# A change to a kernel

A Trainium2 kernel in raw Bass. Each change is traced through the code before it is run; then its result is given, and at the end why.

## The inputs

From the reference program:

~~~python
kernel_name = 'mk_adj_resnorm_d4_adj_r2_8dc669'
~~~

The reference program's inputs, by name, type and shape:

~~~text
x: float32 [32, 256, 256]
adj: float32 [32, 256, 256]
nodemask: bool [32, 256]
L0_gnn_W: float32 [256, 512]
L1_gnn_W1: float32 [256, 256]
L1_gnn_b1: float32 [256]
L1_gnn_W2: float32 [256, 256]
L1_gnn_b2: float32 [256]
L1_gnn_W3: float32 [256, 256]
L1_gnn_b3: float32 [256]
L2_gnn_W_qkv: float32 [256, 1536]
L2_gnn_W_out: float32 [512, 256]
L2_gnn_b_out: float32 [256]
L3_gnn_W_qk: float32 [128, 256]
L3_gnn_W_v: float32 [256, 256]
~~~

## The kernel

This version passes the check below. Parts that the changes do not touch are left out, as marked.

~~~python
from contextlib import ExitStack
import numpy as np
import concourse.bass as bass
from concourse import mybir
F32 = mybir.dt.float32
F32R = mybir.dt.float32r
ALU = mybir.AluOpType
ACT = mybir.ActivationFunctionType
AX = mybir.AxisListType
def graph_blocks_kernel(nc, x_d, adj_d, nodemask, xT_d, adjT_d, w0_d, w123_d, L1_b1, L1_b2, L1_b3, wqkv_d, wout_d,
                        L2_bout, w3_d, out):
    G, N, F = out.shape
    P = 128
    NT = N // P
# ... lines 15 to 23 left out
    BIG = 2.0 ** 100
    L3C = 2 * D + F
    HALF = 16
    assert (N, F, PAIRS, G % 2) == (256, 256, 4, 0)
    out_d = out.rearrange("g (n p) f -> g p n f", p=P)
    ctx = ExitStack()
    with ctx:
        def sb(name, shape, dt=F32):
            return ctx.enter_context(nc.sbuf_tensor(name, shape, dt))
        def sem(name):
            return ctx.enter_context(nc.semaphore(name))
        def sems(name, n=2):
            return [sem(f"{name}_{i}") for i in range(n)]
        w123_raw = sb("w123_raw", [P, 3, FT, F])
        work = sb("work", [P, 2, 2 * NT * 2 * N])
# ... lines 39 to 44 left out
        one = sb("one", [1, 1])
# ... lines 46 to 52 left out
        mask_all_u8 = sb("mask_all_u8", [G, N], nodemask.dtype)
        mask_all = sb("mask_all", [G, N])
        mask_col = sb("mask_col", [P, NT, G])
        big_col = sb("big_col", [P, NT, G])
        mask_row = sb("mask_row", [P, 2, N], nodemask.dtype)
        x_sb = sb("x_sb", [P, 2, NT, F])
        adj_sb = sb("adj_sb", [P, 2, NT, N])
        xT_sb = sb("xT_sb", [P, 2, FT, N])
        adjT_sb = sb("adjT_sb", [P, 2, NT, N])
        exp_adj = sb("exp_adj", [P, NT, N])
        adj_junk = sb("adj_junk", [P, NT, N])
        deg = sb("deg", [P, NT])
        rdeg = sb("rdeg", [P, NT])
        extra = sb("extra", [P, 2, NT, N])
        minus_big = sb("minus_big", [P, 2, NT, N])
        sb("space_0", [P, HALF])
        adjT = [sb(f"adjT_{s}", [P, ADJS, NT, N], F32R) for s in "hl"]
        sb("space_1", [P, HALF])
        fT = [sb(f"fT_{s}", [P, FT, N], F32R) for s in "hl"]
# ... lines 72 to 76 left out
        hid = sb("hid", [P, FT, N])
        hidT = [sb(f"hidT_{s}", [P, FT, N], F32R) for s in "hl"]
# ... lines 79 to 81 left out
        x2T = [sb(f"x2T_{s}", [P, FT, N], F32R) for s in "hl"]
        v_sb = sb("v_sb", [P, NT, INNER])
        w0_raw = v_sb
        qkT = [sb(f"qkT_{s}", [P, 2, 2, N + HALF], F32R)[:, :, :, 0:N] for s in "hl"]
        prob = work[:, 0].rearrange("p (a i h j) -> p a i h j", a=2, i=NT, h=2)
        shift = sb("shift", [P, 2, 2, NT])
        psum_exp = sb("psum_exp", [P, 2, 2, NT])
        rsum = sb("rsum", [P, 2, 2, NT])
        probT = work[:, 1].rearrange("p (a h j i) -> p a h j i", a=2, h=2, j=NT)
        sb("space_2", [P, HALF // 2])
        oT = [sb(f"oT_{s}", [P, PAIRS, N], F32R) for s in "hl"]
        x3_pre = sb("x3_pre", [P, NT, F])
        x3 = sb("x3", [P, NT, F])
        x3T = [sb(f"x3T_{s}", [P, FT, N], F32R) for s in "hl"]
        qkv3 = sb("qkv3", [P, NT, L3C])
        w3_raw = qkv3
        k3 = sb("k3", [P, NT, 2, D], F32R)
        gate_junk = sb("gate_junk", [P, NT, 2, D])
        minus_gate = sb("minus_gate", [P, NT])
# ... lines 101 to 108 stand in the diff
        wout_raw = y_sb.rearrange("p b t f -> p (b t) f")
        early_sup, early_hidT = ([o[:, 2 * i:2 * i + 2] for o in oT] for i in range(2))
        def fT_of(g):
            return x3T if g == 1 else fT
        def sup_of(g):
            return early_sup if g == 1 else sup
        def hid_of(g):
            return x3_pre if g == 1 else hid
        def hidT_of(g):
            return early_hidT if g == 1 else hidT
        bn = sb("bn", [P, 4, NT, 6])
        mv = sb("mv", [P, 4, NT, 2])
        rstd = sb("rstd", [P, 4, NT])
        minus_mean = sb("minus_mean", [P, 2, NT])
        centre = sb("centre", [P, 2, NT])
        psum = ctx.enter_context(nc.psum_tensor("psum", [P, 8, 512], F32))
# ... lines 125 to 130 left out
        Y = 4
        X3T = 4
        PROJ3 = 0
        ADJK = 4
        GATE_ROW = 5
        GATE_COL = 5
        SUP = (5, 4, 1)
        HID = (1, 5)
        QK = (3, 6, 1, 0)
        SCORES = (2, 6, 4, 0)
        PROBT = ((6, 1), (7, 6), (2, 3), (5, 0))
        PV = (6, 7, 1, 0)
        MASK = 0
        def bank(n):
# ... lines 145 to 150 stand in the diff
        (dma_mask, dma_w3, dma_wqkv, dma_wout, dma_biases) = (
# ... lines 152 to 157 stand in the diff
        act_x3, act_y = sem("act_x3"), sem("act_y")
        (pe_mask, pe_w0, pe_w3, pe_xT, pe_adjT, pe_sup0, pe_self, pe_agg, pe_gcn, pe_x2T, pe_v,
         pe_qk, pe_scores, pe_probT, pe_pv, pe_y, pe_x3T, pe_proj3, pe_adjk, pe_gate_row, pe_gate_col) = (
            sem(n) for n in ("pe_mask", "pe_w0", "pe_w3", "pe_xT", "pe_adjT", "pe_sup0", "pe_self", "pe_agg",
                             "pe_gcn", "pe_x2T", "pe_v", "pe_qk", "pe_scores", "pe_probT", "pe_pv",
                             "pe_y", "pe_x3T", "pe_proj3", "pe_adjk", "pe_gate_row", "pe_gate_col"))
        pe_sup, pe_hid = sems("pe_sup", 3), sems("pe_hid")
        (act_w, act_mask, act_mask_fp, act_xT, act_adjT, act_deg, act_exp_adj, act_minus_big, act_sup0, act_self,
         act_x1_hi, act_x2T, act_v, act_qk, act_exp, act_probT, act_oT, act_x3T, act_qkv3, act_gate_exp,
         act_gate_col) = (
            sem(n) for n in ("act_w", "act_mask", "act_mask_fp", "act_xT", "act_adjT", "act_deg", "act_exp_adj",
                             "act_minus_big", "act_sup0", "act_self", "act_x1_hi", "act_x2T", "act_v", "act_qk",
                             "act_exp", "act_probT", "act_oT", "act_x3T", "act_qkv3", "act_gate_exp",
                             "act_gate_col"))
        act_sup, act_hid, act_hid_hi = sems("act_sup", 3), sems("act_hid"), sems("act_hid_hi")
        (dve_w, dve_xT, dve_adjT, dve_deg, dve_rdeg, dve_adj_sum, dve_extra, dve_sup0, dve_agg, dve_x1_pre,
         dve_x1_b3, dve_x1_lo, dve_x2_pre, dve_x2_bout, dve_x2T, dve_qk, dve_scores, dve_rsum, dve_prob, dve_oT,
         dve_x3_pre, dve_x3T, dve_k3_hi, dve_k3, dve_gate,
         dve_gate_shift, dve_gate_rsum, dve_gate_prob, dve_x4_pre, dve_y) = (
            sem(n) for n in ("dve_w", "dve_xT", "dve_adjT", "dve_deg", "dve_rdeg", "dve_adj_sum", "dve_extra",
                             "dve_sup0", "dve_agg", "dve_x1_pre", "dve_x1_b3", "dve_x1_lo", "dve_x2_pre",
                             "dve_x2_bout", "dve_x2T", "dve_qk", "dve_scores", "dve_rsum", "dve_prob", "dve_oT",
                             "dve_x3_pre", "dve_x3T", "dve_k3_hi", "dve_k3", "dve_gate", "dve_gate_shift",
                             "dve_gate_rsum", "dve_gate_prob", "dve_x4_pre", "dve_y"))
        dve_sup, dve_hid, dve_x = sems("dve_sup", 3), sems("dve_hid"), sems("dve_x", 3)
        dve_bn, dve_mv = sems("dve_bn", 4), sems("dve_mv", 4)
        def once(g):
            return min(g + 1, G)
# ... lines 186 to 189 left out
        def live(g):
            return 0 <= g < G
        def loaded(g):
            return 16 * (g // 2 + 1)
        def x3_done(eng, g):
            if g < ACT_X3:
                reuse(eng, act_x3, once(g))
            else:
                eng.wait_ge(dve_x[2], g - ACT_X3 + 1)
        def y_done(eng, g):
            if g < ACT_Y:
                reuse(eng, act_y, once(g))
            else:
                eng.wait_ge(dve_y, g - ACT_Y + 1)
        def reuse(eng, semaphore, n):
            if n > 0:
                eng.wait_ge(semaphore, n)
# ... lines 207 to 212 stand in the diff
        def _(sp):
            def fetch(dst, src, g, semaphore):
                sp.dma_start(dst[:, g % 2], src[bass.ds(g, 1)].rearrange("g p n f -> (g p) n f")) \
                    .then_inc(semaphore[g % 2], 16)
            def load_x(g):
                fetch(xT_sb, xT_d, g, dma_xT)
            def load_adjT(g):
                fetch(adjT_sb, adjT_d, g, dma_adjT)
            def load_adj(g):
                fetch(adj_sb, adj_d, g, dma_adj)
            def load_nodes(g):
                fetch(x_sb, x_d, g, dma_x)
                sp.dma_start(mask_row[:, g % 2], nodemask[bass.ds(g, 1)].broadcast_to([P, N])) \
                    .then_inc(dma_mask_row[g % 2], 16)
            def load_rest(g):
                load_adjT(g)
                load_adj(g)
                load_nodes(g)
            def load(g):
                reuse(sp, dve_x1_pre, once(g - 2))
                reuse(sp, dve_adjT, once(g - 2))
                reuse(sp, dve_xT, once(g - 2))
                reuse(sp, dve_adj_sum, once(g - 2))
                reuse(sp, act_deg, once(g - 2))
                reuse(sp, dve_extra, once(g - 2))
# ... lines 238 to 243 stand in the diff
                sp.dma_start(out_d[bass.ds(g, 1)].rearrange("g p n f -> (g p) n f"), y_sb[:, b]) \
                    .then_inc(dma_out[b], 16)
            sp.dma_start(mask_all_u8[:, :], nodemask).then_inc(dma_mask, 16)
            load_x(0)
            def load_w0(half):
                sp.dma_start(w0_raw[:, :, (1 - half) * F:(2 - half) * F], w0_d[half]).then_inc(dma_w0[half], 16)
            def load_w123(i):
                sp.dma_start(w123_raw[:, i], w123_d[i]).then_inc(dma_w123[i], 16)
            load_w0(0)
            load_w0(1)
            load_adjT(0)
            load_x(1)
            load_adj(0)
# ... lines 257 to 259 left out
            load_w123(1)
            load_w123(2)
            sp.dma_start(b1_col[:, :], L1_b1.rearrange("(k p) -> p k", p=P), allow_slow_non_contiguous=True) \
                .then_inc(dma_biases, 16)
            sp.dma_start(b2_col[:, :], L1_b2.rearrange("(k p) -> p k", p=P), allow_slow_non_contiguous=True) \
                .then_inc(dma_biases, 16)
            sp.dma_start(b3_row[:, :], L1_b3.rearrange("(a f) -> a f", a=1).broadcast_to([P, F])) \
                .then_inc(dma_biases, 16)
            sp.dma_start(bout_row[:, :], L2_bout.rearrange("(a f) -> a f", a=1).broadcast_to([P, F])) \
                .then_inc(dma_biases, 16)
            load_adj(1)
            load_nodes(1)
            sp.dma_start(wqkv_raw[:, :, :], wqkv_d).then_inc(dma_wqkv, 16)
# ... lines 273 to 280 stand in the diff
                sp.wait_ge(dma_out[b], 16 * (G // 2))
        @block.gpsimd
        def _(pool):
            nc.gpsimd.memset(one[:, :], 1.0)
            nc.gpsimd.memset(eps[:, :], LN_EPS)
            nc.gpsimd.memset(minus_half[:, :], -0.5).then_inc(pool_const, 1)
            nc.gpsimd.memset(ident[:, :], 0.0).then_inc(pool_ident, 1)
            pool.wait_ge(pool_ident, 1)
            nc.gpsimd.affine_select(out=ident[:, :], in_=ident[:, :], compare_op=ALU.not_equal, fill=1.0,
                                    base=0, pattern=[[-1, P]], channel_multiplier=1).then_inc(pool_ident, 1)
            pool.wait_ge(pool_const, 1)
            def norm_rstd(k, g):
                if not live(g):
# ... lines 294 to 300 left out
                if k >= 2 and g < (ACT_X3, ACT_Y)[k - 2]:
                    nc.gpsimd.tensor_scalar(minus_mean[:, k - 2], mv[:, k, :, 0], -1.0, None, ALU.mult) \
# ... lines 303 to 305 left out
                    nc.gpsimd.tensor_tensor(centre[:, k - 2], minus_mean[:, k - 2], rstd[:, k], ALU.mult) \
# ... lines 307 to 338 left out
        def _(act):
# ... lines 340 to 377 left out
            def degrees(g):
# ... lines 379 to 381 left out
                reuse(act, dve_rdeg, once(g - 1))
# ... lines 383 to 386 left out
            def adj_exp(g):
# ... lines 388 to 390 left out
                reuse(act, dve_extra, once(g - 1))
                nc.scalar.activation(exp_adj[:, :, :], adj_sb[:, g % 2], ACT.Exp, scale=-1.0) \
                    .then_inc(act_exp_adj, 1)
            def mask_bias(g):
# ... lines 395 to 399 left out
                for t in range(NT):
                    last = nc.scalar.activation(minus_big[:, g % 2, t], mask_row[:, g % 2], ACT.Copy,
                                                bias=-BIG, scale=big_col[:, t, g:g + 1])
                last.then_inc(act_minus_big, 1)
            def sup0_hi(g):
# ... lines 405 to 410 left out
                else:
                    reuse(act, pe_gcn, once(g - 1))
                    act.wait_ge(pe_sup0, once(g))
                copy(sup_of(g)[0][:, :, :], halves(bank(SUP0))).then_inc(act_sup0, 1)
            def self_copy(g):
# ... lines 416 to 418 left out
                reuse(act, dve_agg, once(g - 1))
# ... lines 420 to 430 left out
            def hidden(layer, g):
# ... lines 432 to 436 left out
                for h in range(FT):
                    last = nc.scalar.activation(hid_of(g)[:, h], bank(HID[layer])[:, h * N:(h + 1) * N], ACT.Relu,
                                                bias=(b1_col, b2_col)[layer][:, h:h + 1])
# ... lines 440 to 462 left out
            def exps(g, p, i):
# ... lines 464 to 466 left out
                for h in range(2):
                    last = nc.scalar.activation(prob[:, p % 2, i, h], prob[:, p % 2, i, h], ACT.Exp,
                                                bias=shift[:, p % 2, h, i:i + 1], scale=-1.0,
# ... lines 470 to 476 left out
            def out_hi(g, p):
                if not live(g):
                    return
                act.wait_ge(pe_pv, nth(g, p))
                copy(oT[0][:, p], bank(PV[p])[:, 0:N]).then_inc(act_oT, 1)
            def x3_hi(g):
                if not live(g):
                    return
                act.wait_ge(pe_x3T, once(g))
                copy(x3T[0][:, :, :], halves(bank(X3T))).then_inc(act_x3T, 1)
            def tail_qkv(g):
                if not live(g):
                    return
                act.wait_ge(pe_proj3, once(g))
                copy(qkv3[:, :, :], bank2(PROJ3)[:, :, 0:L3C]).then_inc(act_qkv3, 1)
            def gate_exps(g):
# ... lines 493 to 504 stand in the diff
                    return
                act.wait_ge(pool_centre[k - 2], once(g))
                if k == 2:
                    reuse(act, dve_x4_pre, once(g - 1))
                if k == 3:
                    reuse(act, dma_out[g % 2], 16 * (g // 2))
                src, dst = ((x3_pre, x3), (x4_pre, y_sb[:, g % 2]))[k - 2]
                for t in range(NT):
                    last = nc.scalar.activation(dst[:, t], src[:, t], ACT.Identity,
                                                bias=centre[:, k - 2, t:t + 1], scale=rstd[:, k, t:t + 1])
                last.then_inc(act_y if k == 3 else act_x3, 1)
            def slot(s):
                probs_t(s - 3, 2, 0)
                probs_t(s - 3, 2, 1)
                hidden(0, s - 1)
                hidden_hi(0, s - 1)
                probs_t(s - 3, 3, 0)
                probs_t(s - 3, 3, 1)
                out_hi(s - 3, 2)
                x_hi(s)
# ... lines 525 to 534 stand in the diff
                adj_exp(s)
                exps(s - 2, 1, 1)
                mask_bias(s - 1)
                adj_hi(s)
                norm_apply(3, s - 5)
                sup_hi(2, s - 1)
                sup0_hi(s)
# ... lines 542 to 548 stand in the diff
                probs_t(s - 2, 1, 1)
                x2_hi(s - 1)
                norm_apply(2, s - 3)
                exps(s - 2, 2, 0)
                exps(s - 2, 2, 1)
                out_hi(s - 2, 0)
                x3_hi(s - 3)
                x1_hi(s)
                exps(s - 2, 3, 0)
                qk_hi(s - 1, 0)
                exps(s - 2, 3, 1)
                sup_hi(0, s)
                tail_qkv(s - 3)
                out_hi(s - 2, 1)
                qk_hi(s - 1, 1)
            def first_graphs():
# ... lines 565 to 672 left out
                out_hi(1, 0)
                out_hi(1, 1)
                exps(1, 3, 1)
                qk_hi(2, 0)
                tail_qkv(0)
                sup_hi(0, 3)
                qk_hi(2, 1)
                probs_t(1, 2, 0)
                probs_t(1, 2, 1)
                probs_t(1, 3, 0)
                hidden(0, 3)
                probs_t(1, 3, 1)
                x_hi(4)
                hidden_hi(0, 3)
# ... lines 687 to 699 stand in the diff
                adj_exp(4)
                sup_hi(2, 3)
                mask_bias(3)
# ... lines 703 to 709 stand in the diff
                probs_t(2, 1, 0)
                probs_t(2, 1, 1)
                norm_apply(2, 1)
                exps(2, 2, 0)
                exps(2, 2, 1)
                x3_hi(1)
                x1_hi(4)
                out_hi(2, 0)
                out_hi(2, 1)
                exps(2, 3, 0)
                qk_hi(3, 0)
                exps(2, 3, 1)
                sup_hi(0, 4)
                tail_qkv(1)
                qk_hi(3, 1)
            def last_graphs():
# ... lines 726 to 737 left out
                gate_exps(G - 3)
                qk_hi(G - 1, 3)
                probs_t(G - 1, 0, 0)
                gate_column(G - 3)
# ... lines 742 to 759 left out
                gate_exps(G - 2)
                gate_column(G - 2)
                x3_hi(G - 1)
                tail_qkv(G - 1)
                gate_exps(G - 1)
                gate_column(G - 1)
# ... lines 766 to 771 left out
        def _(dve):
            V_ = nc.vector
            def f32(ap):
                return ap.bitcast(F32)
            def lo(dst, src, hi_part):
                return V_.tensor_tensor(dst, src, f32(hi_part), ALU.subtract)
# ... lines 778 to 796 left out
            def norm_sums(k, src):
                for t in range(NT):
                    last = V_.bn_stats(out=bn[:, k, t], in_=src[:, t])
                last.then_inc(dve_bn[k], 1)
            def norm_stats(k, g):
# ... lines 802 to 805 left out
                if k == 1:
                    dve.wait_ge(dve_x2_pre, once(g))
                if k == 2:
                    dve.wait_ge(dve_x3_pre, once(g))
                if k == 3:
                    dve.wait_ge(dve_x4_pre, once(g))
                norm_sums(k, (x1_pre, x2_pre, x3_pre, x4_pre)[k])
            def norm_mean(k, g):
# ... lines 814 to 816 left out
                for t in range(NT):
                    last = V_.bn_aggr(out=mv[:, k, t], in_=bn[:, k, t])
                last.then_inc(dve_mv[k], 1)
            def norm_apply(k, g):
# ... lines 821 to 824 left out
                if k == 2:
                    dve.wait_ge(dve_x4_pre, once(g - 1))
                if k == 3:
                    dve.wait_ge(dma_out[g % 2], 16 * (g // 2))
                for t in range(NT):
                    last = V_.tensor_scalar(dst[:, t], src[:, t], mv[:, k, t, 0:1], rstd[:, k, t:t + 1],
                                            ALU.subtract, ALU.mult)
# ... lines 832 to 842 left out
            def degrees(g):
# ... lines 844 to 846 left out
                V_.tensor_scalar(rdeg[:, :], deg[:, :], DEG_EPS, None, ALU.max).then_inc(dve_deg, 1)
                dve.wait_ge(dve_deg, once(g))
                V_.reciprocal(rdeg[:, :], rdeg[:, :]).then_inc(dve_rdeg, 1)
            def adj_sum(g):
# ... lines 851 to 853 left out
                V_.tensor_tensor(exp_adj[:, :, :], exp_adj[:, :, :], adj_sb[:, g % 2], ALU.add) \
                    .then_inc(dve_adj_sum, 1)
            def adj_extra(g):
# ... lines 857 to 861 left out
                reuse(dve, dve_prob, nth2(g - 2, 3, 1))
                dve.wait_ge(dve_adj_sum, once(g))
                for t in range(NT):
                    last = V_.scalar_tensor_tensor(out=extra[:, g % 2, t], in0=mask_row[:, g % 2],
                                                   scalar=mask_col[:, t, g:g + 1], in1=exp_adj[:, t],
                                                   op0=ALU.mult, op1=ALU.mult)
# ... lines 868 to 873 left out
            def aggregate(g):
# ... lines 875 to 879 left out
                for t in range(NT):
                    last = V_.scalar_tensor_tensor(out=x1_pre[:, t], in0=bank(AGG)[:, t * F:(t + 1) * F],
                                                   scalar=rdeg[:, t:t + 1], in1=self_part[:, t],
                                                   op0=ALU.mult, op1=ALU.add)
                last.then_inc(dve_agg, 1)
            def relu_residual(g):
# ... lines 886 to 889 left out
                V_.scalar_tensor_tensor(out=x1_pre[:, :, :], in0=x1_pre[:, :, :], scalar=0.0, in1=x_sb[:, g % 2],
                                        op0=ALU.max, op1=ALU.add).then_inc(dve_x1_pre, 1)
            def bias_sum(dst, src, row):
                return V_.tensor_tensor(dst, src, row[:, :].unsqueeze(1).broadcast_to([P, NT, F]), ALU.add)
# ... lines 894 to 918 left out
            def gcn_out(g):
# ... lines 920 to 922 left out
                V_.tensor_tensor(x2_pre[:, :, :], halves(bank(GCN)), x1_b3[:, :, :], ALU.add) \
                    .then_inc(dve_x2_pre, 1)
# ... lines 925 to 934 left out
            def scores(g, p, i):
# ... lines 936 to 939 left out
                for h in range(2):
                    last = V_.tensor_tensor_reduce(
                        out=prob[:, p % 2, i, h], in0=bank(SCORES[p] + h)[:, i * N:(i + 1) * N],
# ... lines 943 to 945 left out
            def recip_sums(g, p):
# ... lines 947 to 950 left out
                V_.reciprocal(rsum[:, p % 2], psum_exp[:, p % 2]).then_inc(dve_rsum, 1)
            def probs(g, p, h):
# ... lines 953 to 956 left out
                for i in range(NT):
                    last = V_.scalar_tensor_tensor(out=prob[:, p % 2, i, h], in0=prob[:, p % 2, i, h],
                                                   scalar=rsum[:, p % 2, h, i:i + 1], in1=extra[:, g % 2, i],
                                                   op0=ALU.mult, op1=ALU.add)
                last.then_inc(dve_prob, 1)
            def out_lo(g, p):
# ... lines 963 to 965 left out
                lo(oT[1][:, p], bank(PV[p])[:, 0:N], oT[0][:, p]).then_inc(dve_oT, 1)
            def attention_out(g):
# ... lines 968 to 972 left out
                V_.tensor_tensor(x3_pre[:, :, :], halves(bank(Y)), x2_bout[:, g % 2], ALU.add) \
# ... lines 974 to 979 left out
            def tail_k(g):
# ... lines 981 to 983 left out
                V_.tensor_copy(k3[:, :, 0], qkv3[:, :, D:2 * D]).then_inc(dve_k3_hi, 1)
                dve.wait_ge(dve_k3_hi, once(g))
                lo(k3[:, :, 1], qkv3[:, :, D:2 * D], k3[:, :, 0]).then_inc(dve_k3, 1)
            def tail_gate(g):
                if not live(g):
                    return
                dve.wait_ge(pe_adjk, once(g))
                for t in range(NT):
                    last = V_.tensor_tensor_reduce(
                        out=gate_junk[:, t], in0=bank(ADJK)[:, t * P:(t + 1) * P].rearrange("p (a d) -> p a d", a=2),
                        in1=qkv3[:, t, 0:D].unsqueeze(1).broadcast_to([P, 2, D]), scale=-QK_SCALE, scalar=0.0,
                        op0=ALU.mult, op1=ALU.add, accum_out=minus_gate[:, t:t + 1])
                last.then_inc(dve_gate, 1)
# ... lines 997 to 1016 stand in the diff
                    last = V_.scalar_tensor_tensor(out=x4_pre[:, t], in0=qkv3[:, t, 2 * D:L3C],
                                                   scalar=gate_col[:, t:t + 1], in1=x3[:, t],
                                                   op0=ALU.mult, op1=ALU.add)
                last.then_inc(dve_x4_pre, 1)
            def slot(s):
                scores(s - 4, 0, 0)
# ... lines 1023 to 1035 stand in the diff
                probs(s - 4, 0, 0)
# ... lines 1037 to 1042 stand in the diff
                attention_out(s - 5)
                adj_lo(s - 2)
                sup_lo(2, s - 3)
                norm_stats(2, s - 5)
                probs(s - 4, 1, 1)
                gcn_out(s - 3)
                sup0_lo(s - 2)
                norm_mean(2, s - 5)
                norm_stats(1, s - 3)
                norm_mean(1, s - 3)
                aggregate(s - 2)
                relu_residual(s - 2)
                norm_apply(1, s - 3)
                qk_lo(s - 4, 3)
# ... lines 1057 to 1172 left out
                probs(0, 2, 0)
                sup_lo(0, 2)
                probs(0, 2, 1)
                recip_sums(0, 3)
                qk_lo(1, 0)
                probs(0, 3, 0)
                probs(0, 3, 1)
                adj_sum(2)
                qk_lo(1, 1)
                out_lo(0, 1)
                adj_extra(2)
            def last_graphs():
                scores(G - 3, 0, 0)
                hidden_lo(0, G - 2)
# ... lines 1187 to 1196 stand in the diff
                probs(G - 3, 0, 0)
                hidden_lo(1, G - 2)
                degrees(G - 1)
                qk_lo(G - 3, 2)
                recip_sums(G - 3, 1)
                gate_probs(G - 5)
                probs(G - 3, 0, 1)
                probs(G - 3, 1, 0)
                probs(G - 3, 1, 1)
                adj_lo(G - 1)
                attention_out(G - 4)
                sup_lo(2, G - 2)
                norm_stats(2, G - 4)
                gcn_out(G - 2)
# ... lines 1211 to 1236 left out
                recip_sums(G - 3, 3)
                tail_k(G - 4)
                probs(G - 3, 2, 0)
                probs(G - 3, 2, 1)
                probs(G - 3, 3, 0)
                probs(G - 3, 3, 1)
                norm_mean(3, G - 5)
                out_lo(G - 3, 1)
                qk_lo(G - 2, 1)
                x1_bias(G - 1)
                tail_gate(G - 4)
                hidden_lo(0, G - 1)
                scores(G - 2, 0, 0)
# ... lines 1250 to 1264 stand in the diff
                attention_out(G - 3)
                norm_stats(2, G - 3)
                sup_lo(2, G - 1)
                probs(G - 2, 1, 0)
                norm_mean(2, G - 3)
                gcn_out(G - 1)
                probs(G - 2, 1, 1)
                norm_stats(1, G - 1)
                norm_mean(1, G - 1)
                qk_lo(G - 2, 3)
                tail_out(G - 4)
                norm_apply(1, G - 1)
                norm_stats(3, G - 4)
# ... lines 1278 to 1303 left out
                gate_maximum(G - 3)
# ... lines 1305 to 1309 left out
                gate_probs(G - 3)
# ... lines 1311 to 1336 left out
                gate_maximum(G - 2)
                x2_bias(G - 1)
                norm_apply(3, G - 3)
                gate_probs(G - 2)
# ... lines 1341 to 1350 left out
                gate_maximum(G - 1)
                gate_probs(G - 1)
# ... lines 1353 to 1362 left out
        def _(pe):
# ... lines 1364 to 1376 left out
            def block_of(i, size=P):
                return slice(i * size, (i + 1) * size)
            def transpose_tiles(dst, src):
                for r in range(2):
                    for t in range(2):
                        last = nc.tensor.transpose(dst[:, r * N + t * P:r * N + (t + 1) * P],
                                                   src[:, t, block_of(r)], ident[:, :])
# ... lines 1384 to 1387 left out
            def nodes_product(dst, left, right, part, late=LEFT_LATE):
                for t in range(NT):
                    last = product(dst[:, t * F:(t + 1) * F],
                                   [(cut(left, A, k, block_of(t)), cut(right, A, k)) for k in range(FT)],
# ... lines 1392 to 1396 left out
            def mask_columns():
                pe.wait_ge(act_mask_fp, 1)
                for t in range(NT):
                    last = nc.tensor.transpose(bank(MASK)[:, t * G:(t + 1) * G], mask_all[:, block_of(t)],
                                               ident[0:G, 0:G])
                last.then_inc(pe_mask, 1)
            def support0(g, part):
                if not live(g):
                    return
                if part == HI:
                    weights(g, W0)
                    reuse(pe, act_oT, nth(g - 3, 3))
                    pe.wait_ge(act_xT, once(g))
                    reuse(pe, dve_oT, nth(g - 3, 3))
# ... lines 1411 to 1415 left out
            def self_product(g):
# ... lines 1417 to 1420 left out
                reuse(pe, act_self, once(g - 1))
# ... lines 1422 to 1424 left out
            def aggregate(g, part):
                if not live(g):
                    return
                if part == HI:
# ... lines 1429 to 1431 left out
                    reuse(pe, dve_scores, nth2(g - 2, 0, 1))
# ... lines 1433 to 1437 left out
            def mix(g, part):
                if not live(g):
                    return
                if part == HI:
                    pe.wait_ge(act_x1_hi, once(g))
                    reuse(pe, dve_x2_pre, once(g - 1))
                else:
                    pe.wait_ge(dve_x1_lo, once(g))
                last = nodes_product(bank(SUP[0]), fT_of(g), [a[:, g % ADJS] for a in adjT], part)
                if part == LO:
                    last.then_inc(pe_sup[0], 1)
            def support(layer, g, part):
                if not live(g):
                    return
                if part == HI:
                    weights(g, W1 + layer)
# ... lines 1454 to 1459 stand in the diff
                else:
                    if layer == 1:
                        pe.wait_ge(dve_hid[0], once(g))
                    if layer == 2:
                        pe.wait_ge(dve_hid[1], once(g))
                last = nodes_product(bank(SUP[layer]), hidT_of(g), [w[:, layer] for w in w123], part)
                if part == LO:
                    last.then_inc(pe_sup[layer], 1)
            def hidden(layer, g, part):
                if not live(g):
                    return
                if part == HI:
                    pe.wait_ge(act_sup[layer], once(g))
                    if layer == 0:
                        weights(g, W1)
                        reuse(pe, act_qkv3, once(g - 3))
# ... lines 1476 to 1498 left out
            def values(g, part):
# ... lines 1500 to 1511 left out
                for t in range(NT):
                    last = product(bank(VALUES + t), [(cut(x2T, A, k, block_of(t)), cut(wqkv, A, k, 2)) for k in range(FT)],
# ... lines 1514 to 1516 left out
            def qk(g, p):
# ... lines 1518 to 1520 left out
                if (p, g) == (2, 31):
                    reuse(pe, act_qkv3, once(g - 2))
                    pe.wait_ge(dve_x2T, once(g))
                else:
                    pe.wait_ge(dve_x2T, once(g))
                    if p == 1:
                        reuse(pe, dve_oT, nth(g - 1, p - 1))
                    if p == 2:
                        reuse(pe, act_oT, nth(g - 1, p))
                        reuse(pe, dve_oT, nth(g - 1, p))
                    if p == 0:
                        pe.wait_ge(act_x2T, once(g))
                for i in range(2):
                    last = product(bank(QK[p])[:, i * N:(i + 1) * N],
                                   [(cut(wqkv, A, k, i, block_of(p)), cut(x2T, A, k)) for k in range(FT)])
                last.then_inc(pe_qk, 1)
            def scores(g, p):
                if not live(g):
                    return
                if (p, g) == (0, 0):
                    pe.wait_ge(act_self, once(g + 2))
                    pe.wait_ge(dve_qk, nth(g, 0))
                else:
                    pe.wait_ge(dve_qk, nth(g, p))
                    if p == 0:
                        reuse(pe, act_probT, nth2(g - 1, p + 2, 1))
                    if p == 1:
                        reuse(pe, dve_oT, nth(g - 1, p))
# ... lines 1549 to 1555 stand in the diff
                        for h in range(2):
                            rows = slice(h * D, (h + 1) * D)
                            last = mm(bank(SCORES[p] + h)[:, i * N:(i + 1) * N],
                                      qkT[left][rows, p % 2, 0, block_of(i)], qkT[right][rows, p % 2, 1],
                                      start=n == 0 and i == 0, stop=n == 2 and i == NT - 1)
                last.then_inc(pe_scores, 1)
            def probs_t(g, p, h):
                if not live(g):
                    return
                if (p, h, g) == (0, 0, 31):
                    pe.wait_ge(dve_prob, nth2(g, 0, 0))
                else:
                    pe.wait_ge(dve_prob, nth2(g, p, h))
                    if p == 1 and h == 1:
# ... lines 1570 to 1575 left out
                    if p == 3 and h == 1:
                        reuse(pe, act_qkv3, once(g - 1))
                transpose_tiles(bank(PROBT[p][h]), prob[:, p % 2, :, h]).then_inc(pe_probT, 1)
            def attend(g, p):
# ... lines 1580 to 1595 left out
                for k in range(NT):
                    for h in range(2):
                        last = mm(bank(PV[p])[h * D:(h + 1) * D, 0:N], v_sb[:, k, (2 * p + h) * D:(2 * p + h + 1) * D],
                                  probT[:, p % 2, h, k], start=k == 0, stop=k == NT - 1)
                last.then_inc(pe_pv, 1)
            def project_out(g, part):
# ... lines 1602 to 1610 left out
                for t in range(NT):
                    last = product(bank(Y)[:, t * F:(t + 1) * F],
                                   [(cut(oT, A, p, block_of(t)), cut(wout, A, p)) for p in ((0, 1, 2), (3,))[part]],
# ... lines 1614 to 1622 left out
            def tail_project(g, part):
# ... lines 1624 to 1631 left out
                for t in range(NT):
                    last = product(bank(PROJ3 + t)[:, 0:L3C],
                                   [(cut(x3T, A, k, block_of(t)), cut(w3, A, k)) for k in range(FT)],
                                   LEFT_LATE[part], opens=part == HI, closes=part == LO)
                if part == LO:
                    last.then_inc(pe_proj3, 1)
            def tail_adj_k(g):
                if not live(g):
                    return
                pe.wait_ge(dve_k3, once(g))
                for t in range(NT):
                    at = t * P
                    for k in range(NT):
                        mm(bank(ADJK)[:, at:at + 2 * D], adjT[0][:, g % ADJS, k, block_of(t)],
                           k3[:, k].rearrange("p a d -> p (a d)"), start=k == 0, stop=False)
                    for k in range(NT):
                        last = mm(bank(ADJK)[:, at:at + D], adjT[1][:, g % ADJS, k, block_of(t)], k3[:, k, 0],
# ... lines 1649 to 1655 stand in the diff
                    last = nc.tensor.transpose(bank(GATE_ROW)[0:1, t * P:(t + 1) * P], minus_gate[:, t:t + 1],
# ... lines 1657 to 1669 stand in the diff
                tail_adj_k(s - 5)
                hidden(0, s - 2, LO)
                probs_t(s - 4, 2, 0)
                probs_t(s - 4, 2, 1)
                probs_t(s - 4, 3, 0)
                probs_t(s - 4, 3, 1)
                scores(s - 3, 0)
# ... lines 1677 to 1683 stand in the diff
                support0(s - 1, HI)
                hidden(1, s - 2, HI)
                hidden(1, s - 2, LO)
                support0(s - 1, LO)
                self_product(s - 1)
                project_out(s - 4, HI)
                project_out(s - 4, LO)
                support(2, s - 2, HI)
                support(2, s - 2, LO)
                values(s - 3, HI)
                gcn_out(s - 2, HI)
                gcn_out(s - 2, LO)
                values(s - 3, LO)
# ... lines 1697 to 1703 stand in the diff
                x2_transpose(s - 2)
                probs_t(s - 3, 1, 1)
                scores(s - 3, 2)
                scores(s - 3, 3)
                attend(s - 3, 0)
                attend(s - 3, 1)
                x3_transpose(s - 4)
                qk(s - 2, 0)
                tail_project(s - 4, HI)
                mix(s - 1, HI)
                mix(s - 1, LO)
                tail_project(s - 4, LO)
                qk(s - 2, 1)
# ... lines 1717 to 1824 left out
                tail_project(0, HI)
                tail_project(0, LO)
                mix(3, LO)
                qk(2, 1)
            def last_graphs():
                hidden(0, G - 1, HI)
                tail_adj_k(G - 4)
                hidden(0, G - 1, LO)
                probs_t(G - 3, 2, 0)
                probs_t(G - 3, 2, 1)
                probs_t(G - 3, 3, 0)
                probs_t(G - 3, 3, 1)
                scores(G - 2, 0)
# ... lines 1838 to 1844 stand in the diff
                qk(G - 2, 2)
                hidden(1, G - 1, HI)
                hidden(1, G - 1, LO)
                project_out(G - 3, HI)
                project_out(G - 3, LO)
                support(2, G - 1, HI)
                support(2, G - 1, LO)
                values(G - 2, LO)
# ... lines 1853 to 1859 stand in the diff
                probs_t(G - 2, 1, 1)
                scores(G - 2, 2)
                scores(G - 2, 3)
                x2_transpose(G - 1)
                attend(G - 2, 0)
                attend(G - 2, 1)
                x3_transpose(G - 3)
                qk(G - 1, 0)
                tail_project(G - 3, HI)
                tail_project(G - 3, LO)
                qk(G - 1, 1)
                qk(G - 1, 2)
                probs_t(G - 2, 2, 0)
# ... lines 1873 to 1880 left out
                gate_row(G - 3)
# ... lines 1882 to 1884 left out
                gate_column(G - 3)
# ... lines 1886 to 1905 left out
                gate_row(G - 2)
                project_out(G - 1, HI)
                project_out(G - 1, LO)
                gate_column(G - 2)
# ... lines 1910 to 1917 left out
                gate_row(G - 1)
                keep_busy(7, 11)
                gate_column(G - 1)
# ... lines 1921 to 1957 left out
~~~

## The check

Each version is built for the chip and then run in the instruction-level simulator with its race detector on. The run must end, and the outputs must be finite and agree with the reference within bounds. A version can fail by a data race, a semaphore race, a deadlock, NaN or inf, wrong values, a read of memory that it has not written, or a refusal by the build. The simulator fills memory that was never written with NaN and refuses most reads of bytes that still belong to an earlier tile.

## Change 1, to the kernel above

~~~diff
--- before.py
+++ after.py
@@ -101,8 +101,9 @@
         gate_shift = sb("gate_shift", [1, 1])
         gate_sum = sb("gate_sum", [1, 1])
         gate_rsum = sb("gate_rsum", [1, 1])
-        gate_exp = sb("gate_exp", [1, N])
-        gate_prob = sb("gate_prob", [1, N])
+        gate_row = sb("gate_row", [1, P, NT])
+        gate_exp = sb("gate_exp", [1, P, NT])
+        gate_prob = sb("gate_prob", [1, P, NT])
         gate_col = sb("gate_col", [P, NT])
         x4_pre = sb("x4_pre", [P, NT, F])
         y_sb = sb("y_sb", [P, 2, NT, F])
@@ -145,6 +146,8 @@
             return psum[:, n]
         def bank2(n):
             return psum[:, n:n + 2]
+        def psum_row():
+            return bank(GATE_ROW)[0:1, 0:N].rearrange("a (t p) -> a p t", t=NT)
         def halves(ap):
             return ap.rearrange("p (a b) -> p a b", a=2)
         dma_w0, dma_w123 = sems("dma_w0"), sems("dma_w123", 3)
@@ -152,6 +155,7 @@
             sem(n) for n in ("dma_mask", "dma_w3", "dma_wqkv", "dma_wout", "dma_biases"))
         dma_x, dma_adj, dma_mask_row, dma_out = (sems(n) for n in ("dma_x", "dma_adj", "dma_mask_row", "dma_out"))
         dma_xT, dma_adjT = sems("dma_xT"), sems("dma_adjT")
+        dma_gate_row, dma_gate_col = sem("dma_gate_row"), sem("dma_gate_col")
         pool_const, pool_ident = sem("pool_const"), sem("pool_ident")
         pool_var, pool_rstd = sems("pool_var", 4), sems("pool_rstd", 4)
         pool_minus, pool_centre = sems("pool_minus"), sems("pool_centre")
@@ -207,6 +211,7 @@
         W0, W1, W2, W3TH, W_QKV, W_OUT, W_LAST = 1, 3, 4, 5, 6, 8, 9
         BIAS_DMAS = 4
         FIRST, LAST = 5, G + 1
+        DMA_GATE = G - 3
         ACT_X3, ACT_Y = G - 2, G - 3
         block = ctx.enter_context(nc.Block())
         @block.sync
@@ -238,6 +243,14 @@
                 reuse(sp, act_minus_big, once(g - 2))
                 load_x(g)
                 load_rest(g)
+            def turn_gate(g):
+                sp.wait_ge(dve_gate, once(g))
+                reuse(sp, act_gate_exp, once(g - 1))
+                sp.dma_start(gate_row[:, :, :], minus_gate[:, :]).then_inc(dma_gate_row, 16)
+            def turn_gate_probs(g):
+                sp.wait_ge(dve_gate_prob, once(g))
+                reuse(sp, dve_x4_pre, once(g - 1))
+                sp.dma_start(gate_col[:, :], gate_prob[:, :, :]).then_inc(dma_gate_col, 16)
             def store(g):
                 b = g % 2
                 y_done(sp, g)
@@ -273,8 +286,12 @@
             sp.dma_start(wout_raw[:, :, :], wout_d).then_inc(dma_wout, 16)
             sp.dma_start(w3_raw[:, :, :], w3_d).then_inc(dma_w3, 16)
             for k in range(2, G + 6):
+                if 0 <= k - 5 < DMA_GATE:
+                    turn_gate(k - 5)
                 if live(k):
                     load(k)
+                if 0 <= k - 5 < DMA_GATE:
+                    turn_gate_probs(k - 5)
                 if live(k - 6):
                     store(k - 6)
             for b in range(2):
@@ -493,12 +510,13 @@
                 if not live(g):
                     return
                 act.wait_ge(dve_gate_shift, once(g))
-                nc.scalar.activation(gate_exp[:, :], bank(GATE_ROW)[0:1, 0:N], ACT.Exp, bias=gate_shift[:, :],
+                row = gate_row if g < DMA_GATE else psum_row()
+                nc.scalar.activation(gate_exp[:, :, :], row[:, :, :], ACT.Exp, bias=gate_shift[:, :],
                                      scale=-1.0, accum_out=gate_sum[:, :]).then_inc(act_gate_exp, 1)
             def gate_column(g):
-                if not live(g):
-                    return
-                act.wait_ge(pe_gate_col, once(g))
+                if g < DMA_GATE:
+                    return
+                act.wait_ge(pe_gate_col, g - DMA_GATE + 1)
                 copy(gate_col[:, :], bank(GATE_COL)[:, 0:NT]).then_inc(act_gate_col, 1)
             def norm_apply(k, g):
                 if not live(g) or g >= (ACT_X3 if k == 2 else ACT_Y):
@@ -525,10 +543,10 @@
                 degrees(s)
                 exps(s - 2, 0, 0)
                 out_hi(s - 3, 3)
-                gate_exps(s - 4)
                 sup_hi(1, s - 1)
                 exps(s - 2, 0, 1)
                 qk_hi(s - 2, 2)
+                gate_exps(s - 4)
                 exps(s - 2, 1, 0)
                 hidden(1, s - 1)
                 hidden_hi(1, s - 1)
@@ -542,7 +560,6 @@
                 values(s - 2)
                 self_copy(s)
                 qk_hi(s - 2, 3)
-                gate_column(s - 4)
                 probs_t(s - 2, 0, 0)
                 probs_t(s - 2, 0, 1)
                 probs_t(s - 2, 1, 0)
@@ -687,13 +704,13 @@
                 out_hi(1, 2)
                 out_hi(1, 3)
                 adj_hi(4)
-                gate_exps(0)
                 sup_hi(1, 3)
                 exps(2, 0, 0)
                 exps(2, 0, 1)
                 exps(2, 1, 0)
                 exps(2, 1, 1)
                 qk_hi(2, 2)
+                gate_exps(0)
                 hidden(1, 3)
                 hidden_hi(1, 3)
                 self_copy(4)
@@ -703,7 +720,6 @@
                 sup0_hi(4)
                 values(2)
                 qk_hi(2, 3)
-                gate_column(0)
                 probs_t(2, 0, 0)
                 probs_t(2, 0, 1)
                 x2_hi(3)
@@ -997,20 +1013,29 @@
             def gate_maximum(g):
                 if not live(g):
                     return
-                dve.wait_ge(pe_gate_row, once(g))
-                V_.tensor_reduce(gate_shift[:, :], bank(GATE_ROW)[0:1, 0:N], AX.X, ALU.min).then_inc(dve_gate_shift, 1)
+                if g < DMA_GATE:
+                    dve.wait_ge(dma_gate_row, 16 * once(g))
+                    V_.tensor_reduce(gate_shift[:, :], gate_row.rearrange("a p t -> a (p t)"), AX.X, ALU.min) \
+                        .then_inc(dve_gate_shift, 1)
+                else:
+                    dve.wait_ge(pe_gate_row, g - DMA_GATE + 1)
+                    V_.tensor_reduce(gate_shift[:, :], bank(GATE_ROW)[0:1, 0:N], AX.X, ALU.min) \
+                        .then_inc(dve_gate_shift, 1)
             def gate_probs(g):
                 if not live(g):
                     return
                 dve.wait_ge(act_gate_exp, once(g))
                 V_.reciprocal(gate_rsum[:, :], gate_sum[:, :]).then_inc(dve_gate_rsum, 1)
                 dve.wait_ge(dve_gate_rsum, once(g))
-                V_.tensor_scalar(gate_prob[:, :], gate_exp[:, :], gate_rsum[:, :], None, ALU.mult) \
+                V_.tensor_scalar(gate_prob[:, :, :], gate_exp[:, :, :], gate_rsum[:, :], None, ALU.mult) \
                     .then_inc(dve_gate_prob, 1)
             def tail_out(g):
                 if not live(g):
                     return
-                dve.wait_ge(act_gate_col, once(g))
+                if g < DMA_GATE:
+                    dve.wait_ge(dma_gate_col, 16 * once(g))
+                else:
+                    dve.wait_ge(act_gate_col, g - DMA_GATE + 1)
                 y_done(dve, g - 1)
                 x3_done(dve, g)
                 for t in range(NT):
@@ -1023,13 +1048,12 @@
                 hidden_lo(0, s - 3)
                 scores(s - 4, 0, 1)
                 out_lo(s - 5, 2)
-                gate_maximum(s - 6)
                 x1_bias(s - 3)
                 out_lo(s - 5, 3)
-                gate_probs(s - 6)
                 scores(s - 4, 1, 0)
                 sup_lo(1, s - 3)
                 x_lo(s - 2)
+                gate_maximum(s - 6)
                 scores(s - 4, 1, 1)
                 recip_sums(s - 4, 0)
                 qk_lo(s - 4, 2)
@@ -1037,6 +1061,7 @@
                 probs(s - 4, 0, 1)
                 degrees(s - 2)
                 hidden_lo(1, s - 3)
+                gate_probs(s - 6)
                 adj_sum(s - 2)
                 recip_sums(s - 4, 1)
                 probs(s - 4, 1, 0)
@@ -1187,10 +1212,10 @@
                 out_lo(G - 4, 2)
                 scores(G - 3, 0, 1)
                 scores(G - 3, 1, 0)
-                gate_maximum(G - 5)
                 out_lo(G - 4, 3)
                 scores(G - 3, 1, 1)
                 x_lo(G - 1)
+                gate_maximum(G - 5)
                 sup_lo(1, G - 2)
                 recip_sums(G - 3, 0)
                 x1_bias(G - 2)
@@ -1250,15 +1275,15 @@
                 scores(G - 2, 0, 1)
                 scores(G - 2, 1, 0)
                 scores(G - 2, 1, 1)
-                gate_maximum(G - 4)
-                gate_probs(G - 4)
                 out_lo(G - 3, 2)
                 sup_lo(1, G - 1)
                 recip_sums(G - 2, 0)
+                gate_maximum(G - 4)
                 adj_extra(G - 1)
                 out_lo(G - 3, 3)
                 probs(G - 2, 0, 0)
                 probs(G - 2, 0, 1)
+                gate_probs(G - 4)
                 qk_lo(G - 2, 2)
                 hidden_lo(1, G - 1)
                 recip_sums(G - 2, 1)
@@ -1454,6 +1479,7 @@
                     if layer == 2:
                         reuse(pe, dve_qk, nth(g - 1, layer))
                     if layer == 1:
+                        reuse(pe, dve_gate, once(g - 3))
                         pe.wait_ge(act_hid_hi[0], once(g))
                     if layer == 2:
                         pe.wait_ge(act_hid_hi[1], once(g))
@@ -1549,7 +1575,6 @@
                     if p == 3:
                         pe.wait_ge(act_probT, nth2(g, p - 3, 1))
                     if p == 2:
-                        reuse(pe, act_gate_col, once(g - 2))
                         pe.wait_ge(dve_x2_pre, once(g + 1))
                 for n, (left, right) in enumerate(ALL):
                     for i in range(NT):
@@ -1649,7 +1674,7 @@
                                   start=False, stop=k == NT - 1)
                 last.then_inc(pe_adjk, 1)
             def gate_row(g):
-                if not live(g):
+                if g < DMA_GATE:
                     return
                 pe.wait_ge(dve_gate, once(g))
                 for t in range(NT):
@@ -1657,13 +1682,12 @@
                                                ident[:, :])
                 last.then_inc(pe_gate_row, 1)
             def gate_column(g):
-                if not live(g):
+                if g < DMA_GATE:
                     return
                 pe.wait_ge(dve_gate_prob, once(g))
                 pe.wait_ge(act_gate_exp, once(g))
-                pe.wait_ge(dve_x2_pre, once(g + 3))
                 for t in range(NT):
-                    last = nc.tensor.transpose(bank(GATE_COL)[:, t:t + 1], gate_prob[:, block_of(t)], one[:, :])
+                    last = nc.tensor.transpose(bank(GATE_COL)[:, t:t + 1], gate_prob[:, :, t], one[:, :])
                 last.then_inc(pe_gate_col, 1)
             def slot(s):
                 hidden(0, s - 2, HI)
@@ -1677,7 +1701,6 @@
                 scores(s - 3, 1)
                 attend(s - 4, 2)
                 attend(s - 4, 3)
-                gate_row(s - 5)
                 support(1, s - 2, HI)
                 support(1, s - 2, LO)
                 qk(s - 3, 2)
@@ -1697,7 +1720,6 @@
                 aggregate(s - 1, HI)
                 aggregate(s - 1, LO)
                 qk(s - 3, 3)
-                gate_column(s - 5)
                 probs_t(s - 3, 0, 0)
                 probs_t(s - 3, 0, 1)
                 probs_t(s - 3, 1, 0)
@@ -1838,7 +1860,6 @@
                 scores(G - 2, 1)
                 attend(G - 3, 2)
                 attend(G - 3, 3)
-                gate_row(G - 4)
                 support(1, G - 1, HI)
                 support(1, G - 1, LO)
                 values(G - 2, HI)
@@ -1853,7 +1874,6 @@
                 gcn_out(G - 1, HI)
                 gcn_out(G - 1, LO)
                 qk(G - 2, 3)
-                gate_column(G - 4)
                 probs_t(G - 2, 0, 0)
                 probs_t(G - 2, 0, 1)
                 probs_t(G - 2, 1, 0)
~~~

### Trace

1. Hunks, in order.
- Buffers: `gate_row [1,P,NT]` is new; `gate_exp` and `gate_prob` change from `[1,N]` to `[1,P,NT]`.
- `psum_row()` views bank 5 as p, t. Semaphores `dma_gate_row` and `dma_gate_col` are new, and `DMA_GATE = G - 3`.
- SP: `turn_gate` (minus_gate to gate_row) and `turn_gate_probs` (gate_prob to gate_col) are placed around `load(k)`.
- ACT: `gate_exps` picks its source and moves behind `qk_hi(s - 2, 2)`; `gate_column` runs only for late graphs.
- DVE: `gate_maximum` and `tail_out` split by graph; `gate_maximum` and `gate_probs` move later.
- PE: `support(1)` gains a wait on `dve_gate`; `scores(p=2)` loses `act_gate_col`; `gate_row`/`gate_column` leave the slots and run only for late graphs; `gate_column` loses its `dve_x2_pre` wait.

2. Numbers. The tests for graph 31 suggest G = 32, so DMA_GATE = 29. Graphs 0 to 28 use DMA, and 29, 30, 31 use the PE. PE increments `pe_gate_row` to 1, 2, 3, and DVE waits `g - DMA_GATE + 1` = 1, 2, 3. The `pe_gate_col` and `act_gate_col` counts match likewise. DMA waits are 16·(g+1), so graph 0 waits for 16, graph 14 for 240 and graph 28 for 464.

3. Element order. The source `minus_gate[p,t]` is read p first, then t, and lands at `gate_row[0,p,t]`. The return `gate_prob[0,p,t]` lands at `gate_col[p,t]`. For late graphs the transpose writes bank 5 at t·128+p, and `"a (t p) -> a p t"` reads it as p, t, so `gate_exp` has the same layout. `gate_prob[:, :, t]` takes 128 elements at step 2 on partition 0, which is a free-dimension step and legal. The minimum does not depend on order. Each DMA has 256 elements on each side, with a leading dimension of 1 on one side and contiguous runs of two fp32. Whether the builder accepts ranks 3 and 2 together is not shown.

4. Could two increments meet one wait? `turn_gate(g)` first waits `dve_gate >= g+1`. `tail_gate(g)` follows `gate_maximum(g-1)` on DVE, which waited for the full 16·g. So only one gate_row DMA is in flight. `turn_gate_probs(g)` waits for `dve_x4_pre >= g` through `once(g - 1)`, and `tail_out(g-1)` waited for 16·g on `dma_gate_col`. The Trainium skill on DMA semaphores warns about two DMAs in flight on one semaphore; that does not arise here.

5. Reuse of bytes.
- `gate_row`: DVE reads it, then ACT waits `dve_gate_shift` and reads it. SP waits `act_gate_exp >= g` before rewriting.
- `minus_gate`: `tail_gate(g+1)` follows `gate_maximum(g)`, which waited for the DMA.
- `gate_prob`: `gate_probs(g+1)` follows `tail_out(g)` in the visible pattern, since `norm_mean(3, G-5)` comes before `gate_probs(G-4)`, and `tail_out(G-4)` before `gate_probs(G-3)`.
- `gate_col` at the switch: ACT writes graph 29 after PE waits `dve_gate_prob` 30, which DVE issues after `tail_out(28)`. That read and the DMA before it are ordered.

6. Can SP block itself? For k = 5, `turn_gate(0)` needs `tail_gate(0)`, at about DVE slot 5. `load(5)` feeds `x_hi(5)` in ACT slot 5, which pairs with DVE slot 7. In the middle, k = 20: `turn_gate(15)` is issued before `load(20)`. `load(20)` needs `act_minus_big` 19 from `mask_bias(18)` in ACT slot 19. That follows `exps(17,1,1)`, which needs DVE `scores(17,1,1)` in slot 21, behind `gate_maximum(15)`. The DMA which that needs is already issued. `turn_gate_probs(15)` then waits for `gate_probs(15)` in the same DVE slot, and `tail_out(15)` follows. `store(14)` needs ACT `norm_apply(3, 14)` in slot 19, after `mask_bias(18)`, and needs nothing that SP has yet to issue. The last is k = 33, graph 28. No cycle.

7. Moved compute. In ACT slot s, `gate_exps(s-4)` stands after `qk_hi(s-2, 2)` and before `exps(s-2, 1, 0)`. DVE slot s+2 runs `scores(1,0)`, `sup_lo(1)`, `x_lo`, `gate_maximum`. `x_lo` needs `x_hi(s)`, earlier on ACT. `gate_probs` after `hidden_lo(1)` needs ACT `hidden(1)`, after `gate_exps`, whose shift is already made. In `last_graphs`, `gate_maximum(G-4)` follows `recip_sums(G-2,0)`, needing `exps(G-2,0,1)`, which ACT runs before `gate_exps`. All close.

8. Bank 4. `tail_gate` reads ADJK in bank 4, and SUP[1] is bank 4. The old order came from `gate_row(s-5)` just before `support(1, s-2)`. The new `reuse(pe, dve_gate, once(g - 3))` with g = s-2 waits for graph s-5. Graph 3 waits for 1; graph 31 waits for 29, which is graph 28. This replaces it exactly.

9. Bank 5 in slots. With the PE gate writes gone for graphs below 29, scores(2) in banks 4 and 5 no longer meets an ACT copy of gate columns, so the removed wait is not needed there. `dve_x2_pre` for graph s-2 is still waited in `scores(s-3, 2)` through `once(g + 1)`. Between them lie `probs_t(s-3, 0..1, *)` in banks 6, 1, 7, 6; the GCN bank is defined in left-out lines.

10. Late graphs in bank 5. The removed wait for g = 31 was `act_gate_col >= 30`, the copy of graph 29. Because the old version ended, `gate_column(29)` stood before `scores(31, 2)` on PE. Does anything still order ACT's copy before that write? The printed waits are `dve_qk` for (31,2) and `dve_x2_pre` 32; neither depends on the copy. Earlier PE work could carry it: ACT has `probs_t(G-1,0,0)` and then `gate_column(G-3)`, and a later `probs_t` on ACT, or a DVE result after `tail_out(29)`, would cover it if PE waited for it first. Those PE lines, 1886 to 1905, are left out, so this stays open and no fault is shown.

11. The other removed wait in `gate_column`, `dve_x2_pre` 32: `gate_row(G-3)` already wrote the same bank 5, after `dve_gate` of graph 29. `tail_gate(G-3)` is not printed, but it falls after `gcn_out(G-1)` by the pattern, which closes it. The column transpose waits for `act_gate_exp`, so the row is read before it is overwritten.

12. Space: `gate_row` adds 1 KiB per partition. The total cannot be formed.

13. Weighing. The DMA handshakes, counts, layouts and bank 4 replacement hold. The riskiest new access is SP's write of `gate_row` over live data, closed by `reuse(sp, act_gate_exp, once(g - 1))`. The remaining doubt is bank 5 between the ACT copy of graph 29 and `scores(31, 2)`, a possible data race whose deciding lines are not printed. The forecast is a pass, with that race as the main alternative.

Verdict before the run: it passes the check (chance of passing: 68 in 100).

### Result

The version failed with a data race.

~~~text
PsumBankConflict: PSUM bank conflict (core 0): PE WRITE(psum) and the earlier Activation READ(psum) both use PSUM bank 5, partitions 0-31, and nothing orders them: the earlier instruction is Activation instruction #1897 and engine PE is only synchronized with Activation instructions through #1896.
Prior Instruction I-4999 : ACT Activation wait:S[pe_gate_col]>=1 out=[dt.float32@gate_col_set:[[2, 128], [1, 2]]] in=[dt.float32@psum_set+2560:[[4096, 128], [1, 2]], 0, 1, 0] func=ActivationFunctionType.Copy  update:S[act_gate_col]++1
Current Instruction I-23426 :  PE Matmult out=[dt.float32@psum_set+2560:[[4096, 128], [1, 256]]] in=[dt.float32r@qkT_h_set+69904:[[1088, 64], [1, 256]], dt.float32r@qkT_h_set+69632:[[1088, 64], [1, 128]]] start_tensor_calc=True stop_tensor_calc=False tile_size=(64, 128) tile_position=(64, 0) 
~~~

## Trying a fix

Step 10 found it: Activation #1897, waiting `pe_gate_col` >= 1, is graph 29's copy. The PE write to bank 5 is `scores(31, 2)`, head 1, ordered only through #1896. The removed `act_gate_col` wait must return, counting late copies only: 31 - 29 - 1 = 1.

~~~diff
--- before.py
+++ after.py
@@ -1576,4 +1576,5 @@
                         pe.wait_ge(act_probT, nth2(g, p - 3, 1))
                     if p == 2:
+                        reuse(pe, act_gate_col, g - DMA_GATE - 1)
                         pe.wait_ge(dve_x2_pre, once(g + 1))
                 for n, (left, right) in enumerate(ALL):
~~~

`act_gate_col` reaches 1 when ACT finishes the copy of graph 29, so `scores(31, 2)` starts after that read. For graphs up to 30 the count is zero or negative and `reuse` emits nothing. The original kernel waited for the same copy at the same place, so a new cycle is unlikely, and no memory is added. The main risk is a second bank 5 or buffer race in the unprinted tail, hidden by this one. Chance of passing: 88 in 100.

The patched version passed the check.

The run confirms that the restored wait closes the bank 5 race and that no second fault shows in the simulator; the patched version was not run on a chip. The patch cures the fault. It puts back one wait, for graph 31 alone, so PE again holds `scores(31, 2)` until ACT has copied the gate columns of graph 29. The DMA path for graphs 0 to 28 is kept whole.

## Why change 1 failed

The rule behind the message: two engines on one PSUM bank and one quadrant of 32 partitions need an ordering between their accesses. The message names ACT's copy for graph 29 and a PE write to bank 5 from rows 64 and up of `qkT`, which is `SCORES[2] + 1`. `scores(G - 2, 2)` is printed before `gate_row(G - 3)`, so the write after the copy's columns is `scores(31, 2)`; its own call is in left-out lines. Before the change, `reuse(pe, act_gate_col, once(g - 2))` supplied it at p = 2, for every graph that had a gate copy to wait for.

A run on the chip could go wrong. The Trainium skill's PSUM page says a TensorE write colliding with a ScalarE read on one bank and quadrant raises `PSUM_COLLISION` and gives wrong reads. Even without a collision, an early matmul overwrites the gate columns before they are copied (not run).

The trace in hindsight. Step 10 named the exact pair and bank, and found that `dve_qk` and `dve_x2_pre` do not depend on the copy. It then left the question open on the supposition that "Earlier PE work could carry it", and step 13 forecast a pass. The failing run shows that no earlier PE work carried it.

The printed code leaned the same way. The `act_probT` waits in `scores` belong to p = 0 and p = 3, not p = 2, and the deleted line was the only printed wait of `scores` at p = 2 on that copy. PE still runs `gate_column(G - 3)`, so the hazard survived for that graph while its guard went. The patched version gives the guard back with a count that starts at graph 29.

Step 9 is right, and it speaks only of the DMA-turned graphs. Step 11 leaned on "by the pattern". Better support is printed: `norm_mean(2, G - 3)` stands directly before `gcn_out(G - 1)`, and `tail_gate(G - 3)` needs that mean through x3.

To carry over. When a change moves most iterations off a PSUM path but keeps it for the last ones, check each deleted wait against the remaining iterations. Where no other wait orders the same accesses, keep it, and re-base its count from the first iteration that still increments the semaphore.
